# A change to a kernel

A Trainium2 kernel in raw Bass. Each change is traced through the code before it is run; then its result is given, and at the end why.

## The inputs

From the reference program:

~~~python
kernel_name = 'mk_flamingo_gated_d1_seqx_r8_10fcb5'
~~~

The reference program's inputs, by name, type and shape:

~~~text
x: float32 [16, 128, 128]
ctx_1024: float32 [16, 128, 128]
g_xattn: float32 [1]
g_ffn: float32 [1]
L0_xattn_wq_w: float32 [128, 128]
L0_xattn_wq_b: float32 [128]
L0_xattn_wk_w: float32 [128, 128]
L0_xattn_wk_b: float32 [128]
L0_xattn_wv_w: float32 [128, 128]
L0_xattn_wv_b: float32 [128]
L0_xattn_wo_w: float32 [128, 128]
L0_xattn_wo_b: float32 [128]
L0_ffn_gate_w: float32 [8, 128]
L0_ffn_gate_b: float32 [8]
L0_ffn_w1: float32 [8, 512, 128]
L0_ffn_b1: float32 [8, 512]
L0_ffn_w2: float32 [8, 128, 512]
L0_ffn_b2: float32 [8, 128]
~~~

## The kernel

This version passes the check below. Parts that the changes do not touch are left out, as marked.

~~~python
import concourse.bass as bass
from concourse import mybir
from contextlib import ExitStack
F32 = mybir.dt.float32
F16 = mybir.dt.float16
BF16 = mybir.dt.bfloat16
I32 = mybir.dt.int32
U32 = mybir.dt.uint32
ALU = mybir.AluOpType
ACT = mybir.ActivationFunctionType
AX = mybir.AxisListType
NB, T, D = 16, 128, 128
NTOK = NB * T
NH, DH = 16, 8
NG = 4
SLOT = 32
NE, HID = 8, 512
HC = HID // 128
NBLK = NTOK // 128 + NE - 1
CB = 4
NC = NB // CB
CT = CB * T
EPS = 1e-5
SCALE = float(DH) ** -0.5
VC = 2 * (DH + 1)
ROW = 2 * D + 8
W_W2, W_B1, W_B2 = HID, HID + HC * D, HID + HC * D + HC
WCOL = W_B2 + D
REGION = NTOK + 128
NROWS = NE * REGION + 128
C_ID = 0
C_W = C_ID + 128
C_GATE = C_W + 4 * D
# ... lines 34 to 41 left out
V_BV, V_BO, V_GB, V_GAIN = 0, D, 2 * D, 2 * D + NE
NVEC = V_GAIN + 2
def program(nc, x, ctxT, vecs, wexp, b2r, constf, consth, onesh, out):
    ctx = ExitStack()
    with ctx:
# ... lines 47 to 50 left out
        def sem(name):
            return ctx.enter_context(nc.semaphore(name))
        q_dram = nc.dram_tensor("q_stack", (NG, 4, DH, 3, NTOK), F16).ap()
        k_dram = nc.dram_tensor("k_stack", (NG, 4, SLOT, NTOK), F16).ap()
        sorted_dram = nc.dram_tensor("sorted_rows", (NROWS, ROW), F32).ap()
        x_sb = sb("x_sb", [128, NB, D])
        ctx_sb = sb("ctx_sb", [128, NTOK])
        vec_sb = sb("vec_sb", [128, NVEC])
# ... lines 59 to 62 left out
        ident = cf[:, C_ID:C_ID + 128]
        w_sb = cf[:, C_W:C_GATE].rearrange("p (n d) -> p n d", n=4)
        gate_sb = cf[:, C_GATE:C_GATE + NE]
        cols_sb = cf[:, C_COL:C_COL + 2]
        ident_h = ch[:, 0:128]
        before_h = ch[:, 128:256]
        ones_h = ch[:, 256:384]
# ... lines 70 to 75 left out
        q_part = sb("q_part", [128, 2, 2, CT], F16)
        k_part = sb("k_part", [128, 2, 2, CT], F16)
        v_sb = sb("v_sb", [128, NB, NH, VC], F16)
        q_st = sb("q_st", [128, NG, 4, NTOK], F16)
        k_st = sb("k_st", [128, NG, NTOK], F16)
        ones_row = sb("ones_row", [1, 128])
        mx = sb("mx", [128, 2, NH])
        mcol = sb("mcol", [128, 2, 32], F16)
        mT = sb("mT", [8, 2, NG, T], F16)
# ... lines 85 to 91 stand in the diff
        attn = sb("attn", [128, 2, D])
        attnT = sb("attnT", [128, 2, T])
        token_row = sb("token_row", [128, NB, ROW])
        stats2 = sb("stats2", [128, NB, 6])
        mv2 = sb("mv2", [128, NB, 2])
        ve2 = sb("ve2", [128, NB])
# ... lines 98 to 100 left out
        x2T = ctx_sb[:, 0:CT]
# ... lines 102 to 106 left out
        onehot_h = sb("onehot_h", [128, NB, NE], F16)
        base = sb("base", [128, NB, NE])
        wmax = sb("wmax", [128, NB])
        ones8 = sb("ones8", [128, NE])
        nbc = ctx_sb[:, CT:CT + NE * NB].rearrange("p (e j) -> p e j", e=NE)
        ble, bgone = (ctx_sb[:, n * CT:n * CT + NBLK * NE].rearrange("p (n e) -> p n e", n=NBLK) for n in (2, 3))
# ... lines 113 to 137 left out
        res = over_q(2, D)
        outb = over_q(OBUF, D)
        bankA = [ps(f"bankA{n}", [128, 512]) for n in range(2)]
        bankC = ps("bankC", [128, 4 * 512])
        bankU = ps("bankU", [128, 512])
        bankX = ps("bankX", [128, 512])
        bankC_ = [bankC[:, 512 * i:512 * i + 512] for i in range(4)]
        ld_const, ld_half, ld_vec, ld_exp, ld_b2 = (sem(n) for n in ("ld_const", "ld_half", "ld_vec", "ld_exp", "ld_b2"))
        ld_x = [sem(f"ld_x{c}") for c in range(NC)]
        ld_ctx = [sem(f"ld_ctx{c}") for c in range(NC)]
        q_zero = [sem(f"q_zero{c}") for c in range(NC)]
        ones_in_k, v_init, fill_done, ids_done = (sem(n) for n in ("ones_in_k", "v_init", "fill_done", "ids_done"))
# ... lines 150 to 157 stand in the diff
        k_ready = [sem(f"k_ready{c}") for c in range(NC)]
        tg_done, b2g_done = sem("tg_done"), sem("b2g_done")
        s1_mm, max_done, m_hi, m_lo, mT_mm, mT_ev = (
            sem(n) for n in ("s1_mm", "max_done", "m_hi", "m_lo", "mT_mm", "mT_ev"))
        m_ready = [sem(f"m_ready{n}") for n in range(4)]
        s2_mm, exp_done, lo_pool, lo_dve, pv_mm = (
            sem(n) for n in ("s2_mm", "exp_done", "lo_pool", "lo_dve", "pv_mm"))
        usum_done, rden_done, attn_done, attnT_mm, attnT_ev, wo_mm, x2_done = (
            sem(n) for n in ("usum_done", "rden_done", "attn_done", "attnT_mm", "attnT_ev", "wo_mm", "x2_done"))
        bn2, agg2, eps2, std2_done, rst2, nmr2_done, xn2_act, xn2_dve = (
            sem(n) for n in ("bn2", "agg2", "eps2", "std2_done", "rst2", "nmr2_done", "xn2_act", "xn2_dve"))
        x2T_mm, x2T_ev, gate_mm, gate_ev = (sem(n) for n in ("x2T_mm", "x2T_ev", "gate_mm", "gate_ev"))
        route, onehot_done, rank_mm, base_done, slot_done, count_mm, pad_rows, block_rows = (
            sem(n) for n in ("route", "onehot_done", "rank_mm", "base_done", "slot_done", "count_mm", "pad_rows", "block_rows"))
        scattered, spare_init, padded = (sem(n) for n in ("scattered", "spare_init", "padded"))
        blk_in = [sem(f"blk_in{n}") for n in range(NBUF)]
        w_in = [sem(f"w_in{n}") for n in range(WBUF)]
        bT_mm, bT_ev, h_mm, h_act, h_dve, y_mm, res_done, out_done = (
            sem(n) for n in ("bT_mm", "bT_ev", "h_mm", "h_act", "h_dve", "y_mm", "res_done", "out_done"))
        out_sent = [sem(f"out_sent{n}") for n in range(OBUF)]
        TOKS = [slice(c * CT, (c + 1) * CT) for c in range(NC)]
        xbank, kbank, vbank, qbank = bankU, *bankC_[0:3]
        S2_LAG = 3
# ... lines 181 to 191 stand in the diff
        def lo_count(b, n):
            return 2 * b + n + 1 if b < DRAIN else DRAIN + b + 1
        LAST = NB - CB
        def of_act(b):
            return b + 1 if b < LAST else LAST + (b - LAST) // 2 + 1
        def of_dve(b):
# ... lines 198 to 201 left out
        def pad_region(queue, first):
            queue.wait_ge(pad_rows, 1)
            queue.wait_ge(fill_done, 1)
# ... lines 205 to 208 left out
        def _(sp):
            def load_x(c):
                sp.dma_start(x_sb[:, c * CB:(c + 1) * CB, :],
                             x[c * CB:(c + 1) * CB].rearrange("b t d -> t b d")).then_inc(ld_x[c], 16)
            def load_ctx(c):
                sp.dma_start(ctx_sb[:, TOKS[c]], ctxT[:, TOKS[c]]).then_inc(ld_ctx[c], 16)
            load_x(0)
            sp.dma_start(cf[:], constf).then_inc(ld_const, 16)
            load_ctx(0)
# ... lines 218 to 227 stand in the diff
                    sp.dma_start(k_dram[:, :, n:3 * DH:3, TOKS[c]].rearrange("g i d t -> (g i) d t"),
                                 k_part[:, c % 2, part, :]).then_inc(k_written[c], 16)
            def write_q(c):
                q_rows = q_dram[:, :, :, :, TOKS[c]].rearrange("g i d n t -> (g i d) n t")
                sp.wait_ge(q_hi, c + 1)
                sp.dma_start(q_rows[:, 0], q_part[:, c % 2, 0, :]).then_inc(q_written[c], 16)
                sp.wait_ge(q_lo, c + 1)
                sp.dma_start(q_rows[:, 1:3], q_part[:, c % 2]).then_inc(q_written[c], 16)
            def read_k(c):
                sp.wait_ge(ones_in_k, 16 * NG)
# ... lines 238 to 240 left out
            def read_q(c):
                sp.wait_ge(q_zero[c], NG)
                sp.wait_ge(q_written[c], 32)
                for i in range(4):
                    sp.dma_start(q_st[SLOT * i:SLOT * i + 3 * DH, :, i, TOKS[c]],
                                 q_dram[:, i, :, :, TOKS[c]].rearrange("g d n t -> (d n) g t")).then_inc(q_ready[c], 16)
            def send_max(b):
# ... lines 248 to 250 left out
                for i in range(4):
                    sp.dma_start(q_st[SLOT * i + 3 * DH:SLOT * i + 3 * DH + 2, :, i, b * T:(b + 1) * T],
# ... lines 253 to 262 left out
            for b in range(NB):
# ... lines 264 to 272 left out
                elif b < 4 + NE:
                    e = b - 4
                    sp.dma_start(experts[:, e, 0:W_B2], wexp[e]).then_inc(ld_exp, 16)
                    if e == 0:
                        sp.dma_start(experts[:, :, W_B2:WCOL], b2r.partition_broadcast(128)).then_inc(ld_b2, 16)
                        sp.wait_ge(fill_done, 1)
# ... lines 279 to 310 left out
        def _(pool):
            pool.memset(q_st[:, NG - 1, :, TOKS[0]].bitcast(U32), 0).then_inc(q_zero[0], 1)
            pool.memset(v_sb[:, :, :, DH:DH + 1], 1.0).then_inc(v_init, 1)
            pool.memset(v_sb[:, :, :, VC - 1:VC], 0.0).then_inc(v_init, 1)
            pool.memset(fill[:], 1.0).then_inc(fill_done, 1)
            pool.memset(ones8[:], 1.0).then_inc(fill_done, 1)
            pool.memset(ones_row[:], 1.0).then_inc(fill_done, 1)
            def zero_q(c):
                for g in range(NG):
                    pool.memset(q_st[:, g, :, TOKS[c]].bitcast(U32), 0).then_inc(q_zero[c], 1)
            def norm1(c):
                pool.wait_ge(nmr1, c + 1)
                if c >= 2:
                    pool.wait_ge(xnT_mm, c - 1)
# ... lines 325 to 344 stand in the diff
                pool.wait_ge(exp_done, 2 * b + n + 1)
                if b >= 2:
                    pool.wait_ge(pv_mm, 4 * (b - 1))
                pool.tensor_tensor(prob_lo[:, b % 2, h0 * T:h1 * T], prob[:, b % 2, h0 * T:h1 * T],
                                   hi_of(prob[:, b % 2, h0 * T:h1 * T]), ALU.subtract).then_inc(lo_pool, 1)
            for b in range(NB):
# ... lines 351 to 355 left out
            pool.tensor_scalar(experts[:, :, W_B2:WCOL], experts[:, :, W_B2:WCOL],
                               tg[:, 1:2], 0.0, ALU.mult, ALU.add).then_inc(b2g_done, 1)
            pool.wait_ge(ids_done, 1)
            for b in range(NB):
# ... lines 360 to 363 left out
                pool.indirect_dma_start(sorted_dram, bass.IndirectOffsetOnAxis(ap=slot[:, b:b + 1], axis=0),
                                        token_row[:, b, :], None, bounds_check=NROWS - 1,
                                        oob_is_err=False).then_inc(scattered, 16)
            def residual_b2(k):
# ... lines 368 to 371 left out
                pool.tensor_tensor(res[:, k % 2, :], blk[:, k % NBUF, D:2 * D], wblk[:, k % WBUF, W_B2:WCOL],
                                   ALU.add).then_inc(res_done, 1)
            def send(k):
                pool.wait_ge(out_done, k + 1)
                pool.indirect_dma_start(out, bass.IndirectOffsetOnAxis(ap=blk[:, k % NBUF, 2 * D:2 * D + 1].bitcast(U32), axis=0),
# ... lines 377 to 387 left out
        def _(act):
            def std_x(c):
                act.wait_ge(eps1, c + 1)
                act.activation(std[:, c * CB:(c + 1) * CB], ve1[:, c * CB:(c + 1) * CB], ACT.Sqrt).then_inc(std1, 1)
            def k_hi_part(c):
                act.wait_ge(k_mm, c + 1)
                if c >= 2:
                    act.wait_ge(k_written[c - 2], 48)
                act.activation(k_part[:, c % 2, 0, :], kbank, ACT.Identity, bias=cols_sb[:, 1:2]).then_inc(k_hi, 1)
            def ev_xnT(c):
                act.wait_ge(xnT_mm, c + 1)
                if c >= 2:
# ... lines 400 to 408 stand in the diff
                    act.wait_ge(q_written[c - 2], 32)
                act.activation(q_part[:, c % 2, 0, :], qbank, ACT.Identity, bias=cols_sb[:, 0:1]).then_inc(q_hi, 1)
            std_x(0)
            act.wait_ge(ld_const, 16)
            k_hi_part(0)
            std_x(1)
            ev_xnT(0)
            q_hi_part(0)
            std_x(2)
            std_x(3)
            act.wait_ge(v_init, 2)
            v_hi_part(0)
            k_hi_part(1)
            ev_xnT(1)
            q_hi_part(1)
            v_hi_part(1)
            act.wait_ge(ld_vec, 16)
            act.activation(tg[:], vec_sb[:, V_GAIN:V_GAIN + 2], ACT.Tanh).then_inc(tg_done, 1)
            def exps(b, half):
                act.wait_ge(s2_mm, 4 * b + 2 * half + 2)
                if b >= 2:
                    act.wait_ge(pv_mm, 4 * (b - 1))
                s = slice(half * 1024, half * 1024 + 1024)
                act.activation(prob[:, b % 2, s], bankC[:, s], ACT.Exp, scale=SCALE).then_inc(exp_done, 1)
            def ev_mT(b):
# ... lines 434 to 436 left out
                act.activation(mT[:, b % 2].rearrange("p g t -> p (g t)"), bankX[0:8, 0:256].bitcast(F16), ACT.Copy).then_inc(mT_ev, 1)
            def ev_attnT(b):
# ... lines 439 to 441 left out
                act.activation(attnT[:, b % 2, :], bankX[:, 0:T], ACT.Copy).then_inc(attnT_ev, 1)
# ... lines 443 to 445 left out
            def norm2(n, batches):
                act.wait_ge(nmr2_done, n + 1)
                for b in batches:
                    act.activation(token_row[:, b, 0:D], token_row[:, b, D:2 * D], ACT.Identity,
                                   bias=nmr2[:, b:b + 1], scale=rstd2[:, b:b + 1]).then_inc(xn2_act, 1)
            def ev_x2T(c):
# ... lines 452 to 458 stand in the diff
                    k_hi_part(i + 2)
                if 0 <= i - 1 < NB:
                    ev_mT(i - 1)
                if i < 2:
                    ev_xnT(i + 2)
                    v_hi_part(i + 2)
                    q_hi_part(i + 2)
                if 0 <= i - S2_LAG < NB:
                    exps(i - S2_LAG, 0)
                if 0 <= i - OUT_LAG < NB:
                    ev_attnT(i - OUT_LAG)
                if 0 <= i - S2_LAG < NB:
                    exps(i - S2_LAG, 1)
                if i in NORM2:
                    std_x2(n, *NORM2[i])
                    n += 1
                if i - 1 in NORM2:
                    c0, c1 = NORM2[i - 1]
                    norm2(n - 1, range(c0 * CB, c1 * CB))
                if i in GATES:
                    ev_x2T(GATES[i])
            std_x2(n, NC - 1, NC)
            norm2(n, range(LAST, NB, 2))
            ev_x2T(NC - 1)
            pad_region(act, 1)
            def ev_bT(k):
# ... lines 485 to 487 left out
                act.activation(bT[:, k % 2, :], bankA[k % 2][:, 0:128], ACT.Copy).then_inc(bT_ev, 1)
            ev_bT(0)
            for k in range(NBLK):
# ... lines 491 to 496 left out
                for c in range(2):
                    act.activation(hT[:, k % 2, c, :], bankC_[2 * (k % 2)][:, c * 128:c * 128 + 128], ACT.Relu,
                                   bias=wblk[:, k % WBUF, W_B1 + c:W_B1 + c + 1]).then_inc(h_act, 1)
        @block.vector
        def _(dve):
# ... lines 502 to 507 left out
            for g in range(NG - 1):
                dve.memset(q_st[:, g, :, TOKS[0]].bitcast(U32), 0).then_inc(q_zero[0], 1)
            def stats_x(c):
                s = slice(c * CB, (c + 1) * CB)
                dve.wait_ge(ld_x[c], 16)
                for b in range(c * CB, (c + 1) * CB):
                    dve.bn_stats(stats[:, b, :], x_sb[:, b, :]).then_inc(bn1, 1)
                for b in range(c * CB, (c + 1) * CB):
                    dve.wait_ge(bn1, b + 1)
                    dve.bn_aggr(mv[:, b, :], stats[:, b, :]).then_inc(agg1, 1)
                dve.wait_ge(agg1, CB * (c + 1))
                dve.tensor_scalar(ve1[:, s], mv[:, s, 1], EPS, None, ALU.add).then_inc(eps1, 1)
            def k_lo_part(c):
# ... lines 521 to 532 stand in the diff
                                         ALU.add, ALU.subtract).then_inc(q_lo, 1)
            stats_x(0)
            scale1(0)
            dve.wait_ge(nmr1, 1)
            for b in range(CB):
                dve.tensor_scalar(xn[:, 0, b, :], x_sb[:, b, :], rstd[:, b:b + 1], nmr[:, b:b + 1],
                                  ALU.mult, ALU.add).then_inc(xn_dve, 1)
            stats_x(1)
# ... lines 541 to 556 stand in the diff
                dve.wait_ge(s1_mm, 4 * b + g + 1)
                if b >= 2 and g == 0:
                    dve.wait_ge(m_lo, b - 1)
                dve.tensor_reduce(mx[:, b % 2, 4 * g:4 * g + 4], bankA[g % 2][:].rearrange("p (i s) -> p i s", i=4),
                                  axis=AX.X, op=ALU.max).then_inc(max_done, 1)
            def max_parts(b, n):
                m = mx[:, b % 2, :].rearrange("p (g i) -> p g i", g=NG)
                c = mcol[:, b % 2, :].rearrange("p (g i n) -> p g i n", g=NG, n=2)
                if n == 0:
                    dve.wait_ge(max_done, 4 * b + 4)
# ... lines 567 to 569 left out
                else:
                    dve.wait_ge(m_hi, b + 1)
                    dve.scalar_tensor_tensor(c[:, :, :, 1], m, -1.0, c[:, :, :, 0], ALU.mult, ALU.subtract).then_inc(m_lo, 1)
            def lo_part(b):
                s = slice(lo_heads(b) * T, NH * T)
                dve.wait_ge(exp_done, 2 * b + 2)
                if b >= 2:
                    dve.wait_ge(pv_mm, 4 * (b - 1))
                dve.tensor_tensor(prob_lo[:, b % 2, s], prob[:, b % 2, s], hi_of(prob[:, b % 2, s]),
                                  ALU.subtract).then_inc(lo_dve, 1)
            def sum_parts(b):
# ... lines 581 to 583 left out
                u = bankU[:, 0:NH * VC].rearrange("p (h n c) -> p h c n", h=NH, n=2)
                dve.tensor_reduce(usum[:], u, axis=AX.X, op=ALU.add).then_inc(usum_done, 1)
            def invert(b):
                dve.wait_ge(usum_done, b + 1)
                dve.reciprocal(rden[:], usum[:, :, DH]).then_inc(rden_done, 1)
            def normalise(b):
# ... lines 590 to 592 left out
                dve.tensor_tensor(attn[:, b % 2, :].rearrange("p (h d) -> p h d", h=NH), usum[:, :, 0:DH],
                                  rden[:].unsqueeze(2).to_broadcast([128, NH, DH]), ALU.mult).then_inc(attn_done, 1)
            def residual(b):
                dve.wait_ge(wo_mm, b + 1)
                if b == 0:
                    dve.wait_ge(tg_done, 1)
                dve.scalar_tensor_tensor(token_row[:, b, D:2 * D], bankX[:, 128:256], tg[:, 0:1], x_sb[:, b, :],
                                         ALU.mult, ALU.add).then_inc(x2_done, 1)
            def stats_x2(b):
                dve.wait_ge(x2_done, b + 1)
                dve.bn_stats(stats2[:, b, :], token_row[:, b, D:2 * D]).then_inc(bn2, 1)
            def aggr_x2(b):
                dve.wait_ge(bn2, b + 1)
                dve.bn_aggr(mv2[:, b, :], stats2[:, b, :]).then_inc(agg2, 1)
            def eps_x2(c0, c1):
                dve.wait_ge(agg2, c1 * CB)
                dve.tensor_scalar(ve2[:, c0 * CB:c1 * CB], mv2[:, c0 * CB:c1 * CB, 1], EPS, None, ALU.add).then_inc(eps2, 1)
            def scale_x2(n, c0, c1):
                s = slice(c0 * CB, c1 * CB)
                dve.wait_ge(std2_done, n + 1)
                dve.reciprocal(rstd2[:, s], std2[:, s]).then_inc(rst2, 1)
                dve.wait_ge(rst2, n + 1)
# ... lines 615 to 623 stand in the diff
                steps[0] += 1
                ins.then_inc(route, 1)
                dve.wait_ge(route, steps[0])
            def choose(c):
                s = slice(c * CB, (c + 1) * CB)
                def wide(a):
                    return a.unsqueeze(2).to_broadcast([128, CB, NE])
                dve.wait_ge(gate_ev, c + 1)
                step(dve.tensor_reduce(lmax[:, s], logit[:, s], axis=AX.X, op=ALU.max))
                step(dve.tensor_tensor(isbest[:, s], logit[:, s], wide(lmax[:, s]), ALU.is_equal))
                step(dve.tensor_tensor(wgt[:, s], isbest[:, s], cf[:, C_E:C_E + NE].unsqueeze(1).to_broadcast([128, CB, NE]),
                                       ALU.mult))
                step(dve.tensor_reduce(wmax[:, s], wgt[:, s], axis=AX.X, op=ALU.max))
                dve.tensor_tensor(onehot_h[:, s], wgt[:, s], wide(wmax[:, s]), ALU.is_equal).then_inc(onehot_done, 1)
            def place(c):
# ... lines 639 to 646 stand in the diff
                step(dve.tensor_reduce(slotf[:, s], picked[:, s], axis=AX.X, op=ALU.add))
                dve.tensor_copy(slot[:, s], slotf[:, s]).then_inc(slot_done, 1)
            n = 0
            for i in range(ROUNDS):
# ... lines 651 to 656 stand in the diff
                    rowmax(i, 0)
                if out_b >= 0:
                    invert(out_b)
                if 0 <= i - 1 < NB:
                    max_parts(i - 1, 1)
                if now:
                    rowmax(i, 1)
                if i < 2:
# ... lines 665 to 671 stand in the diff
                    n += 1
# ... lines 673 to 706 stand in the diff
            dve.tensor_tensor(steer[:, 2 * NBLK:], bankU[:, 0:NE], cf[:, C_REG:C_REG + NE], ALU.add).then_inc(pad_rows, 1)
            place(NC - 1)
            dve.wait_ge(fill_done, 2)
            step(dve.tensor_tensor(nbc, bankU[:, 0:NE].unsqueeze(2).to_broadcast([128, NE, NB]),
                                   cf[:, C_J:C_J + NE * NB].rearrange("p (e j) -> p e j", e=NE), ALU.is_gt))
            step(dve.tensor_reduce(nblk[:], nbc, axis=AX.X, op=ALU.add))
            step(dve.tensor_tensor_scan(bend[:], ones8[:], nblk[:], 0.0, ALU.mult, ALU.add))
            step(dve.tensor_tensor(ble, bend[:].unsqueeze(1).to_broadcast([128, NBLK, NE]),
                                   cf[:, C_B:C_B + NBLK * NE].rearrange("p (n e) -> p n e", n=NBLK), ALU.is_le))
            step(dve.tensor_tensor(bgone, ble, nblk[:].unsqueeze(1).to_broadcast([128, NBLK, NE]), ALU.mult))
            step(dve.tensor_reduce(bexpf[:], ble, axis=AX.X, op=ALU.add))
            step(dve.tensor_reduce(bgonef[:], bgone, axis=AX.X, op=ALU.add))
            step(dve.scalar_tensor_tensor(bwithin[:], bgonef[:], -128.0, cf[:, C_B128:C_B128 + NBLK], ALU.mult, ALU.add))
            step(dve.scalar_tensor_tensor(browf[:], bexpf[:], float(REGION), bwithin[:], ALU.mult, ALU.add))
            dve.tensor_scalar(steer[:, 0:NBLK], bexpf[:], float(NE - 1), None, ALU.min).then_inc(block_rows, 1)
            dve.tensor_scalar(steer[:, NBLK:2 * NBLK], browf[:], float(NE * REGION), None, ALU.min).then_inc(block_rows, 1)
            def relu(k):
# ... lines 724 to 727 left out
                for c in range(2, 4):
                    dve.tensor_scalar(hT[:, k % 2, c, :], bankC_[2 * (k % 2) + 1][:, (c - 2) * 128:(c - 1) * 128],
                                      wblk[:, k % WBUF, W_B1 + c:W_B1 + c + 1], 0.0, ALU.add, ALU.max).then_inc(h_dve, 1)
            def finish(k):
# ... lines 732 to 735 left out
                dve.scalar_tensor_tensor(outb[:, k % OBUF, :], [bankU, bankX][k % 2][:, 0:D], tg[:, 1:2], res[:, k % 2, :],
                                         ALU.mult, ALU.add).then_inc(out_done, 1)
# ... lines 738 to 743 left out
        def _(pe):
            pe.wait_ge(ld_const, 16)
            def project_k(c):
                pe.wait_ge(ld_ctx[c], 16)
                if c:
                    pe.wait_ge(k_lo, c)
                pe.matmul(kbank, w_sb[:, 1, :], ctx_sb[:, TOKS[c]], start=True, stop=True).then_inc(k_mm, 1)
            def transpose_x(c):
                if c:
                    pe.wait_ge(xn_pool, CB * c)
                    pe.wait_ge(xnT_ev, c)
                else:
                    pe.wait_ge(xn_dve, CB)
                for j in range(CB):
                    ins = pe.transpose(xbank[:, j * T:(j + 1) * T], xn[:, c % 2, j, :], ident)
# ... lines 759 to 769 stand in the diff
                if c:
                    pe.wait_ge(q_lo, c)
                pe.matmul(qbank, w_sb[:, 0, :], xnT[:, c % 2, :], start=True, stop=True).then_inc(q_mm, 1)
            for c in range(2):
                project_k(c)
# ... lines 775 to 777 left out
            def scores(b, g):
                if b or g >= 2:
                    pe.wait_ge(max_done, 4 * b + g - 1)
                if g == 0:
                    pe.wait_ge(k_ready[b // CB], 16)
                    pe.wait_ge(q_ready[b // CB], 64)
                for i in range(4):
                    ins = pe.matmul(bankA[g % 2][:, i * T:(i + 1) * T], q_st[:, g, i, b * T:(b + 1) * T],
                                    k_st[:, g, b * T:(b + 1) * T], start=True, stop=True)
                ins.then_inc(s1_mm, 1)
            def shifted(b, g):
                if g == 0:
                    pe.wait_ge(m_ready[b % 4], 64 * (b // 4 + 1))
# ... lines 791 to 797 stand in the diff
                    pe.wait_ge(q_lo, NC)
                pe.matmul(bankC_[g].rearrange("p (i t) -> p i t", i=4), k_st[:, g, b * T:(b + 1) * T],
                          q_st[:, g, :, b * T:(b + 1) * T], start=True, stop=True).then_inc(s2_mm, 1)
            def times_v(b, g):
                if g == 0:
                    pe.wait_ge(usum_done, b) if b else pe.wait_ge(xnT_ev, NC)
                if g % 2 == 0:
                    pe.wait_ge(exp_done, 2 * b + 1 + g // 2)
                if g == 0 or (g == 2 and b < DRAIN):
                    pe.wait_ge(lo_pool, lo_count(b, g // 2))
                if g == (3 if b < DRAIN else 2):
                    pe.wait_ge(lo_dve, b + 1)
                for h in range(4 * g, 4 * g + 4):
                    u = bankU[:, h * VC:(h + 1) * VC]
                    s = slice(h * T, (h + 1) * T)
# ... lines 813 to 822 stand in the diff
                pe.wait_ge(ld_half, 16)
                if i > OUT_LAG:
# ... lines 825 to 831 stand in the diff
                ins.then_inc(mT_mm, 1)
            def attn_T(b):
                i = b + OUT_LAG
                pe.wait_ge(attn_done, b + 1)
# ... lines 836 to 952 stand in the diff
                    pe.wait_ge(bT_ev, k - 1)
                else:
                    pe.wait_ge(gate_ev, NC)
                pe.transpose(bankA[k % 2][:, 0:128], blk[:, k % NBUF, 0:D], ident).then_inc(bT_mm, 1)
            def hidden(k):
# ... lines 958 to 962 left out
                else:
                    pe.wait_ge(base_done, NC)
                for half in range(2):
                    for c in range(2):
                        ins = pe.matmul(bankC_[2 * (k % 2) + half][:, c * 128:(c + 1) * 128],
                                        wblk[:, k % WBUF, (2 * half + c) * 128:(2 * half + c + 1) * 128], bT[:, k % 2, :],
                                        start=True, stop=True)
                    ins.then_inc(h_mm, 1)
            def down(k):
# ... lines 972 to 977 left out
                for c in range(HC):
                    ins = pe.matmul([bankU, bankX][k % 2][:, 0:D], hT[:, k % 2, c, :],
                                    wblk[:, k % WBUF, W_W2 + c * D:W_W2 + (c + 1) * D], start=(c == 0), stop=(c == HC - 1))
                ins.then_inc(y_mm, 1)
# ... lines 982 to 989 left out
def kernel(x, ctx_1024, g_xattn, g_ffn, L0_xattn_wq_w, L0_xattn_wq_b, L0_xattn_wk_w, L0_xattn_wk_b, L0_xattn_wv_w,
# ... lines 991 to 995 left out
    a = {n: np.asarray(v) for n, v in dict(
        x=x, ctx=ctx_1024, gx=g_xattn, gf=g_ffn, wq=L0_xattn_wq_w, wk=L0_xattn_wk_w, wv=L0_xattn_wv_w, wo=L0_xattn_wo_w,
        bq=L0_xattn_wq_b, bk=L0_xattn_wk_b, bv=L0_xattn_wv_b, bo=L0_xattn_wo_b, gw=L0_ffn_gate_w, gb=L0_ffn_gate_b,
        w1=L0_ffn_w1, b1=L0_ffn_b1, w2=L0_ffn_w2, b2=L0_ffn_b2).items()}
# ... lines 1000 to 1002 left out
    constf[:, C_W:C_GATE] = np.concatenate([a[n].T for n in ("wq", "wk", "wv", "wo")], 1)
    constf[:, C_GATE:C_COL] = a["gw"].T
# ... lines 1005 to 1013 left out
    ins = {
        "x": a["x"],
        "ctxT": a["ctx"].transpose(2, 0, 1).reshape(D, NTOK),
        "vecs": np.concatenate([a[n] for n in ("bv", "bo", "gb", "gx", "gf")]),
        "wexp": np.concatenate([
            a["w1"].transpose(0, 2, 1),
            a["w2"].transpose(0, 2, 1).reshape(NE, HC, 128, D).transpose(0, 2, 1, 3).reshape(NE, 128, HC * D),
# ... lines 1021 to 1024 left out
        "onesh": np.ones((NG, 4, DH, NTOK), np.float16),
    }
    ins = {n: np.ascontiguousarray(v) for n, v in ins.items()}
    nc = bacc.Bacc("TRN2", target_bir_lowering=False, num_devices=1)
    aps = {n: nc.dram_tensor("in_" + n, v.shape, mybir.dt.from_np(v.dtype), kind="ExternalInput").ap() for n, v in ins.items()}
    out = nc.dram_tensor("out", (NTOK, D), F32, kind="ExternalOutput").ap()
    program(nc, **aps, out=out)
    r = run_bass_kernel_spmd(nc, [{"in_" + n: v for n, v in ins.items()}], core_ids=[0])
    return r.results[0]["out"].reshape(NB, T, D)
~~~

## The check

Each version is built for the chip and then run in the instruction-level simulator with its race detector on. The run must end, and the outputs must be finite and agree with the reference within bounds. A version can fail by a data race, a semaphore race, a deadlock, NaN or inf, wrong values, a read of memory that it has not written, or a refusal by the build. The simulator fills memory that was never written with NaN and refuses most reads of bytes that still belong to an earlier tile.

## Change 1, to the kernel above

~~~diff
--- before.py
+++ after.py
@@ -85,7 +85,6 @@
         prob = sb("prob", [128, 2, NH * T])
         xn = prob[:, 0, 0:2 * CT].rearrange("p (n b d) -> p n b d", n=2, b=CB)
         xnT = prob[:, 0, 2 * CT:4 * CT].rearrange("p (n t) -> p n t", n=2)
-        v32 = prob[:, 1, 0:2 * CT].rearrange("p (n b d) -> p n b d", n=2, b=CB)
         prob_lo = sb("prob_lo", [128, 2, NH * T], F16)
         usum = sb("usum", [128, NH, DH + 1])
         rden = sb("rden", [128, NH])
@@ -150,8 +149,8 @@
         bn1, agg1, eps1, std1, rst1, nmr1, xn_dve, xn_pool = (
             sem(n) for n in ("bn1", "agg1", "eps1", "std1", "rst1", "nmr1", "xn_dve", "xn_pool"))
         xnT_mm, xnT_ev, q_mm, k_mm, v_mm = (sem(n) for n in ("xnT_mm", "xnT_ev", "q_mm", "k_mm", "v_mm"))
-        q_hi, q_lo, k_hi, k_lo, v_32, v_hi, v_lo = (
-            sem(n) for n in ("q_hi", "q_lo", "k_hi", "k_lo", "v_32", "v_hi", "v_lo"))
+        q_hi, q_lo, k_hi, k_lo, v_hi, v_lo = (
+            sem(n) for n in ("q_hi", "q_lo", "k_hi", "k_lo", "v_hi", "v_lo"))
         q_written = [sem(f"q_written{c}") for c in range(NC)]
         k_written = [sem(f"k_written{c}") for c in range(NC)]
         q_ready = [sem(f"q_ready{c}") for c in range(NC)]
@@ -181,11 +180,8 @@
         PV_LAG = 4
         OUT_LAG = 5
         ROUNDS = NB + OUT_LAG
-        NORM2 = {13: (0, 2), 17: (2, 3)}
-        GATES = {15: 0, 16: 1, 18: 2}
-        X_CHUNKS = 2
-        def ended(i, lag):
-            return sum(r + lag < i for r, c in GATES.items() if c < X_CHUNKS)
+        NORM2 = {13: (0, 2), NB: (2, 3)}
+        GATES = {NB: 0, NB + 1: 1, NB + 2: 2}
         DRAIN = NB - PV_LAG
         def lo_heads(b):
             return 14 if b < DRAIN else 8
@@ -218,10 +214,10 @@
             load_x(1)
             sp.dma_start(vec_sb[:], vecs.partition_broadcast(128)).then_inc(ld_vec, 16)
             load_ctx(1)
+            load_x(2)
+            load_x(3)
             for g in range(NG):
                 sp.dma_start(k_dram[g, :, 3 * DH:SLOT], onesh[g]).then_inc(ones_in_k, 16)
-            load_x(2)
-            load_x(3)
             def write_k(c):
                 for n, part, made in ((0, 0, k_hi), (2, 0, k_hi), (1, 1, k_lo)):
                     sp.wait_ge(made, c + 1)
@@ -325,20 +321,11 @@
                 for b in range(c * CB, (c + 1) * CB):
                     pool.tensor_scalar(xn[:, c % 2, b % CB, :], x_sb[:, b, :], rstd[:, b:b + 1], nmr[:, b:b + 1],
                                        ALU.mult, ALU.add).then_inc(xn_pool, 1)
-            def v_lo_part(c):
-                pool.wait_ge(v_hi, c + 1)
-                pool.tensor_tensor(v_sb[:, c * CB:(c + 1) * CB, :, DH + 1:VC - 1],
-                                   v32[:, c % 2].rearrange("p b (h d) -> p b h d", h=NH),
-                                   v_sb[:, c * CB:(c + 1) * CB, :, 0:DH], ALU.subtract).then_inc(v_lo, 1)
             norm1(1)
-            v_lo_part(0)
             zero_q(1)
             norm1(2)
             norm1(3)
-            v_lo_part(1)
             zero_q(2)
-            v_lo_part(2)
-            v_lo_part(3)
             zero_q(3)
             def lo_part(b, n):
                 h0, h1 = ((0, 8), (8, lo_heads(b)))[n]
@@ -400,9 +387,9 @@
                     act.wait_ge(q_mm, c - 1)
                 act.activation(xnT[:, c % 2, :], xbank[:], ACT.Copy).then_inc(xnT_ev, 1)
             def v_hi_part(c):
-                act.wait_ge(v_32, c + 1)
+                act.wait_ge(v_mm, c + 1)
                 act.activation(v_sb[:, c * CB:(c + 1) * CB, :, 0:DH],
-                               v32[:, c % 2].rearrange("p b (h d) -> p b h d", h=NH), ACT.Copy).then_inc(v_hi, 1)
+                               vbank.rearrange("p (b h d) -> p b h d", b=CB, h=NH), ACT.Copy).then_inc(v_hi, 1)
             def q_hi_part(c):
                 act.wait_ge(q_mm, c + 1)
                 if c >= 2:
@@ -452,7 +439,7 @@
                 act.wait_ge(x2T_mm, c + 1)
                 if c >= 1:
                     act.wait_ge(gate_mm, c)
-                act.activation(x2T, bankX[:] if c < X_CHUNKS else bankA[0][:], ACT.Copy).then_inc(x2T_ev, 1)
+                act.activation(x2T, bankA[0][:], ACT.Copy).then_inc(x2T_ev, 1)
             n = 0
             for i in range(ROUNDS):
                 if i < 2:
@@ -521,12 +508,13 @@
                 dve.wait_ge(k_hi, c + 1)
                 dve.scalar_tensor_tensor(k_part[:, c % 2, 1, :], kbank, cols_sb[:, 1:2], k_part[:, c % 2, 0, :],
                                          ALU.add, ALU.subtract).then_inc(k_lo, 1)
-            def v_part(c):
-                dve.wait_ge(v_mm, c + 1)
-                if c >= 2:
-                    dve.wait_ge(v_lo, c - 1)
-                dve.tensor_tensor(v32[:, c % 2], vbank.rearrange("p (b n) -> p b n", b=CB),
-                                  vec_sb[:, V_BV:V_BV + D].unsqueeze(1).to_broadcast([128, CB, D]), ALU.add).then_inc(v_32, 1)
+            def v_lo_part(c):
+                dve.wait_ge(v_hi, c + 1)
+                if c == 0:
+                    dve.wait_ge(v_init, 2)
+                dve.tensor_tensor(v_sb[:, c * CB:(c + 1) * CB, :, DH + 1:VC - 1],
+                                  vbank.rearrange("p (b h d) -> p b h d", b=CB, h=NH),
+                                  v_sb[:, c * CB:(c + 1) * CB, :, 0:DH], ALU.subtract).then_inc(v_lo, 1)
             def q_lo_part(c):
                 dve.wait_ge(q_hi, c + 1)
                 dve.scalar_tensor_tensor(q_part[:, c % 2, 1, :], qbank, cols_sb[:, 0:1], q_part[:, c % 2, 0, :],
@@ -541,16 +529,15 @@
             dve.wait_ge(ld_const, 16)
             k_lo_part(0)
             scale1(1)
+            stats_x(2)
             q_lo_part(0)
-            dve.wait_ge(ld_vec, 16)
-            v_part(0)
-            stats_x(2)
+            v_lo_part(0)
             scale1(2)
             stats_x(3)
             scale1(3)
             k_lo_part(1)
             q_lo_part(1)
-            v_part(1)
+            v_lo_part(1)
             dve.tensor_copy(token_row[:, :, 2 * D:ROW].bitcast(I32),
                             cf[:, C_TOK:C_TOK + NB].unsqueeze(2).to_broadcast([128, NB, ROW - 2 * D])).then_inc(ids_done, 1)
             def rowmax(b, g):
@@ -615,9 +602,8 @@
                 dve.scalar_tensor_tensor(nmr2[:, s], mv2[:, s, 0], -1.0, rstd2[:, s], ALU.mult, ALU.mult).then_inc(nmr2_done, 1)
             def ev_gate(c):
                 dve.wait_ge(gate_mm, c + 1)
-                bank = bankX if c < X_CHUNKS else bankA[1]
                 dve.tensor_tensor(logit[:, c * CB:(c + 1) * CB, :],
-                                  bank[:, 0:CB * NE].rearrange("p (b e) -> p b e", b=CB),
+                                  bankA[1][:, 0:CB * NE].rearrange("p (b e) -> p b e", b=CB),
                                   vec_sb[:, V_GB:V_GB + NE].unsqueeze(1).to_broadcast([128, CB, NE]), ALU.add).then_inc(gate_ev, 1)
             steps = [0]
             def step(ins):
@@ -639,8 +625,7 @@
                 s = slice(c * CB, (c + 1) * CB)
                 dve.wait_ge(onehot_done, c + 1)
                 dve.wait_ge(rank_mm, c + 1)
-                bank = bankX if c < X_CHUNKS else bankC_[0]
-                dve.tensor_tensor(base[:, s], bank[:, 0:CB * NE].rearrange("p (b e) -> p b e", b=CB),
+                dve.tensor_tensor(base[:, s], bankA[1][:, 0:CB * NE].rearrange("p (b e) -> p b e", b=CB),
                                   cf[:, C_REG:C_REG + NE].unsqueeze(1).to_broadcast([128, CB, NE]), ALU.add).then_inc(base_done, 1)
                 dve.wait_ge(base_done, c + 1)
                 step(dve.tensor_tensor(picked[:, s], base[:, s], onehot_h[:, s], ALU.mult))
@@ -651,6 +636,8 @@
                 now, out_b = i < NB, i - OUT_LAG
                 if out_b >= 0:
                     sum_parts(out_b)
+                if 1 <= out_b <= NB - OUT_LAG:
+                    residual(out_b - 1)
                 if 0 <= i - 1 < NB:
                     max_parts(i - 1, 0)
                 if now:
@@ -665,7 +652,7 @@
                     k_lo_part(i + 2)
                 if out_b >= 0:
                     normalise(out_b)
-                if out_b >= 1:
+                if 1 <= out_b <= NB - OUT_LAG:
                     stats_x2(out_b - 1)
                 if i - 1 in NORM2:
                     scale_x2(n, *NORM2[i - 1])
@@ -673,34 +660,32 @@
                 if now:
                     rowmax(i, 2)
                 if i < 2:
-                    v_part(i + 2)
+                    v_lo_part(i + 2)
                 if 0 <= i - PV_LAG < NB:
                     lo_part(i - PV_LAG)
-                if out_b >= 1:
+                if 1 <= out_b <= NB - OUT_LAG:
                     aggr_x2(out_b - 1)
                 if now:
                     rowmax(i, 3)
                 if i < 2:
                     q_lo_part(i + 2)
-                if out_b >= 0:
+                if not now:
                     residual(out_b)
+                    stats_x2(out_b)
+                    aggr_x2(out_b)
                 if i in NORM2:
                     eps_x2(*NORM2[i])
+                if i - 2 in GATES:
+                    place(GATES[i - 2])
                 if i - 1 in GATES:
                     ev_gate(GATES[i - 1])
-                if i - 2 in GATES:
-                    choose(GATES[i - 2])
-                if i - 3 in GATES:
-                    place(GATES[i - 3])
-            stats_x2(NB - 1)
-            aggr_x2(NB - 1)
+                    choose(GATES[i - 1])
             eps_x2(NC - 1, NC)
             scale_x2(n, NC - 1, NC)
             dve.wait_ge(nmr2_done, n + 1)
             for b in range(LAST + 1, NB, 2):
                 dve.tensor_scalar(token_row[:, b, 0:D], token_row[:, b, D:2 * D], rstd2[:, b:b + 1], nmr2[:, b:b + 1],
                                   ALU.mult, ALU.add).then_inc(xn2_dve, 1)
-            place(NC - 2)
             ev_gate(NC - 1)
             choose(NC - 1)
             dve.wait_ge(count_mm, 1)
@@ -759,11 +744,15 @@
                 ins.then_inc(xnT_mm, 1)
             def project_v(c):
                 if c:
-                    pe.wait_ge(v_32, c)
+                    pe.wait_ge(v_lo, c)
+                else:
+                    pe.wait_ge(fill_done, 3)
+                    pe.wait_ge(ld_vec, 16)
                 for j in range(CB):
                     b = c * CB + j
+                    pe.matmul(vbank[:, j * D:(j + 1) * D], ones_row[:], vec_sb[0:1, V_BV:V_BV + D], start=True, stop=False)
                     ins = pe.matmul(vbank[:, j * D:(j + 1) * D], ctx_sb[:, b * T:(b + 1) * T], w_sb[:, 2, :],
-                                    start=True, stop=True)
+                                    start=False, stop=True)
                 ins.then_inc(v_mm, 1)
             def project_q(c):
                 pe.wait_ge(xnT_ev, c + 1)
@@ -791,7 +780,6 @@
                 if b >= 1 and g % 2 == 0:
                     pe.wait_ge(exp_done, 2 * b - 1 + g // 2)
                 if b == 0 and g == 0:
-                    pe.wait_ge(v_32, NC)
                     pe.wait_ge(k_lo, NC)
                     pe.wait_ge(v_lo, NC)
                     pe.wait_ge(v_hi, NC)
@@ -813,10 +801,6 @@
                     pe.matmul(u, hi_of(prob[:, b % 2, s]), v_sb[:, b, h, :], start=True, stop=False)
                     ins = pe.matmul(u, prob_lo[:, b % 2, s], v_sb[:, b, h, :], start=False, stop=True)
                 ins.then_inc(pv_mm, 1)
-            def bank_x_free(i):
-                for read, n in ((x2T_ev, ended(i, 0)), (gate_ev, ended(i, 1)), (base_done, ended(i, 3))):
-                    if n:
-                        pe.wait_ge(read, n)
             def max_T(b):
                 i = b + 1
                 pe.wait_ge(m_lo, b + 1)
@@ -825,7 +809,6 @@
                     pe.wait_ge(x2_done, i - OUT_LAG)
                 elif b:
                     pe.wait_ge(mT_ev, b)
-                bank_x_free(i)
                 for g in range(NG):
                     ins = pe.transpose(bankX[0:8, g * T // 2:(g + 1) * T // 2].bitcast(F16),
                                        mcol[:, b % 2, 8 * g:8 * g + 8], ident_h)
@@ -836,117 +819,103 @@
                 pe.wait_ge(mT_ev, min(NB, i))
                 if b:
                     pe.wait_ge(x2_done, b)
-                bank_x_free(i)
                 pe.transpose(bankX[:, 0:T], attn[:, b % 2, :], ident).then_inc(attnT_mm, 1)
             def times_wo(b):
                 pe.wait_ge(attnT_ev, b + 1)
-                if b == 0:
-                    pe.wait_ge(fill_done, 3)
-                    pe.wait_ge(ld_vec, 16)
                 pe.matmul(bankX[:, 128:256], ones_row[:], vec_sb[0:1, V_BO:V_BO + D], start=True, stop=False)
                 pe.matmul(bankX[:, 128:256], attnT[:, b % 2, :], w_sb[:, 3, :], start=False, stop=True).then_inc(wo_mm, 1)
-            def x2_T(c, x2s):
-                if c < X_CHUNKS:
-                    bank = bankX
-                    pe.wait_ge(x2_done, x2s)
-                    if c:
-                        pe.wait_ge(gate_ev, c)
-                else:
-                    bank = bankA[0]
-                    pe.wait_ge(max_done, 4 * NB)
+            def x2_T(c):
+                pe.wait_ge(max_done, 4 * NB)
+                if c:
                     pe.wait_ge(x2T_ev, c)
                 for j in range(CB):
                     b = c * CB + j
                     pe.wait_ge(xn2_act, of_act(b))
                     if of_dve(b):
                         pe.wait_ge(xn2_dve, of_dve(b))
-                    ins = pe.transpose(bank[:, j * T:(j + 1) * T], token_row[:, b, 0:D], ident)
+                    ins = pe.transpose(bankA[0][:, j * T:(j + 1) * T], token_row[:, b, 0:D], ident)
                 ins.then_inc(x2T_mm, 1)
-            def gate(c, x2s):
-                if c < X_CHUNKS:
-                    bank = bankX
-                    pe.wait_ge(x2_done, x2s)
-                else:
-                    bank = bankA[1]
+            def gate(c):
+                if c:
                     pe.wait_ge(gate_ev, c)
+                    pe.wait_ge(base_done, c)
                 pe.wait_ge(x2T_ev, c + 1)
                 for j in range(CB):
-                    ins = pe.matmul(bank[:, j * NE:(j + 1) * NE], x2T[:, j * T:(j + 1) * T], gate_sb, start=True, stop=True)
+                    ins = pe.matmul(bankA[1][:, j * NE:(j + 1) * NE], x2T[:, j * T:(j + 1) * T], gate_sb, start=True, stop=True)
                 ins.then_inc(gate_mm, 1)
-            def rank(c, x2s):
+            def rank(c):
                 pe.wait_ge(onehot_done, c + 1)
-                if c < X_CHUNKS:
-                    bank = bankX
-                    pe.wait_ge(x2_done, x2s)
-                else:
-                    bank = bankC_[0]
-                    pe.wait_ge(exp_done, 2 * NB)
-                    pe.wait_ge(base_done, c)
                 own = onehot_h[:, c * CB:(c + 1) * CB, :].rearrange("p b e -> p (b e)")
-                pe.matmul(bank[:, 0:CB * NE], before_h, own, start=True, stop=False)
+                pe.matmul(bankA[1][:, 0:CB * NE], before_h, own, start=True, stop=False)
                 for j in range(c * CB):
-                    pe.matmul(bank[:, 0:CB * NE], ones_h, onehot_h[:, j, :].unsqueeze(1).to_broadcast([128, CB, NE]),
+                    pe.matmul(bankA[1][:, 0:CB * NE], ones_h, onehot_h[:, j, :].unsqueeze(1).to_broadcast([128, CB, NE]),
                               start=False, stop=False)
                 for j in range(1, CB):
-                    ins = pe.matmul(bank[:, j * NE:CB * NE], ones_h, own[:, 0:(CB - j) * NE], start=False, stop=(j == CB - 1))
+                    ins = pe.matmul(bankA[1][:, j * NE:CB * NE], ones_h, own[:, 0:(CB - j) * NE], start=False, stop=(j == CB - 1))
                 ins.then_inc(rank_mm, 1)
-            for i in range(ROUNDS):
-                now, s2_b, pv_b, out_b = i < NB, i - S2_LAG, i - PV_LAG, i - OUT_LAG
-                shift, use_v, out_now = 0 <= s2_b < NB, 0 <= pv_b < NB, 0 <= out_b < NB
-                if now:
-                    scores(i, 0)
-                if shift:
+            for i in range(NB):
+                s2_b, pv_b, out_b = i - S2_LAG, i - PV_LAG, i - OUT_LAG
+                scores(i, 0)
+                if s2_b >= 0:
                     shifted(s2_b, 0)
                 if i < 2:
                     project_k(i + 2)
-                if now:
-                    scores(i, 1)
-                if 0 <= i - 1 < NB:
+                scores(i, 1)
+                if i >= 1:
                     max_T(i - 1)
                 if i < 2:
                     transpose_x(i + 2)
-                if shift:
+                if s2_b >= 0:
                     shifted(s2_b, 1)
-                if use_v:
+                if pv_b >= 0:
                     times_v(pv_b, 0)
-                if now:
-                    scores(i, 2)
-                if shift:
+                scores(i, 2)
+                if s2_b >= 0:
                     shifted(s2_b, 2)
-                if use_v:
+                if pv_b >= 0:
                     times_v(pv_b, 1)
-                if out_now:
+                if out_b >= 0:
                     attn_T(out_b)
                 if i < 2:
                     project_v(i + 2)
-                if now:
-                    scores(i, 3)
+                scores(i, 3)
                 if i < 2:
                     project_q(i + 2)
-                if use_v:
+                if pv_b >= 0:
                     times_v(pv_b, 2)
-                if out_now:
+                if out_b >= 0:
                     times_wo(out_b)
-                if shift:
+                if s2_b >= 0:
                     shifted(s2_b, 3)
-                if use_v:
+                if pv_b >= 0:
                     times_v(pv_b, 3)
-                x2s = i - OUT_LAG + 1
+            for i in range(NB, ROUNDS):
+                s2_b, pv_b, out_b = i - S2_LAG, i - PV_LAG, i - OUT_LAG
+                if s2_b < NB:
+                    for g in range(NG):
+                        shifted(s2_b, g)
+                if i == NB:
+                    max_T(i - 1)
+                attn_T(out_b)
+                for g in range(NG):
+                    if pv_b < NB:
+                        times_v(pv_b, g)
+                    if g == 1:
+                        times_wo(out_b)
+                if i - 2 in GATES:
+                    rank(GATES[i - 2])
                 if i - 1 in GATES:
-                    gate(GATES[i - 1], x2s)
-                if i - 3 in GATES:
-                    rank(GATES[i - 3], x2s)
+                    gate(GATES[i - 1])
                 if i in GATES:
-                    x2_T(GATES[i], x2s)
-            rank(NC - 2, NB)
-            x2_T(NC - 1, NB)
-            gate(NC - 1, NB)
+                    x2_T(GATES[i])
+            x2_T(NC - 1)
+            gate(NC - 1)
             pe.wait_ge(onehot_done, NC)
             pe.wait_ge(usum_done, NB)
             for b in range(NB):
                 ins = pe.matmul(bankU[:, 0:NE], ones_h, onehot_h[:, b, :], start=(b == 0), stop=(b == NB - 1))
             ins.then_inc(count_mm, 1)
-            rank(NC - 1, NB)
+            rank(NC - 1)
             def block_T(k):
                 pe.wait_ge(blk_in[k % NBUF], 16 * (k // NBUF + 1))
                 if k >= 2:
~~~

### Trace

1. The hunks, in order.
 - `v32`, a view of `prob[:, 1]`, is removed, and so is semaphore `v_32`.
 - `NORM2` becomes `{13: (0, 2), NB: (2, 3)}` and `GATES` becomes `{16: 0, 17: 1, 18: 2}`. `X_CHUNKS` and `ended` go.
 - SP issues `load_x(2)` and `load_x(3)` before the `onesh` loads.
 - Pool loses `v_lo_part`.
 - ACT: `v_hi_part` waits on `v_mm` and reads `vbank` (PSUM). `ev_x2T` reads only `bankA[0]`.
 - DVE: `v_part` is replaced by `v_lo_part`, which reads `vbank` and `v_sb`. In the prologue `stats_x(2)` moves ahead of `q_lo_part(0)`, and `v_lo_part(0)` stands before `scale1(2)` and `stats_x(3)`.
 - DVE: `ev_gate` and `place` read `bankA[1]`. `residual`, `stats_x2`, `aggr_x2`, `choose` and `place` are rescheduled.
 - PE: `project_v` adds a bias matmul and waits on `v_lo`, `fill_done` and `ld_vec`. `bank_x_free` goes. Gate and rank use `bankA[1]`, and the round loop is split.

2. Are the new operands legal? `xbank, kbank, vbank, qbank = bankU, *bankC_[0:3]` makes `vbank` equal to `bankC_[1]`. ACT and DVE may read PSUM. The DVE subtraction takes one PSUM tensor and one SBUF tensor, within the Trainium skill's PSUM page limit of one PSUM tensor input per Vector instruction. The Pool version had to read SBUF, and it is gone. The bias matmul has K=1, with `ones_row[:]` [1,128] and `vec_sb[0:1, V_BV:V_BV + D]` [1,128], output 128x128 fp32. Legal.

3. Does the four-part accumulation in `vbank` hold? For each j, `start=True` is followed directly by `start=False, stop=True` on the same columns. The next j's start clears written-bits of the whole bank but not data, and the earlier group is already complete. The sums stand. `ones_row` is Pool's third `fill_done` increment, covered by `pe.wait_ge(fill_done, 3)`; `vec_sb` is covered by `pe.wait_ge(ld_vec, 16)`.

4. Is `vbank` rewritten too early? `project_v(c)` waits `pe.wait_ge(v_lo, c)`, and `v_lo_part(c - 1)` first did `dve.wait_ge(v_hi, c)`, so both readers are finished. ACT and DVE do not overlap on that bank for one chunk, since the second waits for the first. This closes.

5. Can the prologue make progress across ACT and DVE? The new edge is `dve.wait_ge(v_hi, c + 1)`: for c = 0, DVE stops until `v_hi` is 1. The only producer is `v_hi_part(0)` on ACT. The ACT order, untouched by the diff, is:
 `std_x(0)`, `act.wait_ge(ld_const, 16)`, `k_hi_part(0)`, `std_x(1)`, `ev_xnT(0)`, `q_hi_part(0)`, `std_x(2)`, `std_x(3)`, `act.wait_ge(v_init, 2)`, `v_hi_part(0)`.
 So `v_hi_part(0)` follows `std_x(3)`, which begins `act.wait_ge(eps1, c + 1)`: with c = 3, `eps1 >= 4`.

6. What is `eps1` when DVE reaches `v_lo_part(0)`? One increment comes from each `stats_x`, at `...ALU.add).then_inc(eps1, 1)`. The new DVE order is `stats_x(0)`, `scale1(0)`, the `xn_dve` work, `stats_x(1)`, the wait on `ld_const`, `k_lo_part(0)`, `scale1(1)`, `stats_x(2)`, `q_lo_part(0)`, `v_lo_part(0)`, `scale1(2)`, `stats_x(3)`. At `v_lo_part(0)` three `stats_x` have run, so `eps1` = 3.
 ACT: `std_x(2)` needs 3 and passes; `std_x(3)` needs 4 and stops.
 DVE: `v_lo_part(0)` needs `v_hi` = 1 and stops. The fourth increment is in `stats_x(3)`, two calls behind it on the same queue.

7. Could anything else supply the fourth `eps1`? `scale1` stands in left-out lines, but its part is to produce `rst1` and `nmr1` from `std1`; the only printed `then_inc(eps1, 1)` is in `stats_x`. An extra increment from `scale1` would let `std_x` read `ve1` columns before they are written. ACT and DVE queues are strict FIFO by the Trainium skill's TensorE page, so neither engine steps past its blocked wait. The cycle is `v_lo_part(0)` -> `v_hi_part(0)` -> `std_x(3)` -> `stats_x(3)` -> `v_lo_part(0)`.

8. Why did the earlier order move? Before, `v_part(0)` waited on `v_mm`, which PE supplies without ACT passing `std_x(3)`; then `stats_x(2)` and `stats_x(3)` followed freely, while the `v_hi` wait sat on Pool. Moving `stats_x(2)` up serves `std_x(2)` only. The finding depends on no timing.

9. Does anything fail before that point? Until then the changed work is the earlier x loads, `stats_x(2)` behind `dve.wait_ge(ld_x[c], 16)`, and `project_v(0)`. The exact PE prologue order is in left-out lines, but `project_v(0)` has its own waits. No earlier fault appears.

10. The later rounds, briefly. At i = 16, out_b = 11: `residual(10)` runs, then `residual(11)` under `if not now`, so each batch gets one residual and `x2_done` stays in order. `eps_x2(2, 3)` at 16 needs `agg2` 12, and `aggr_x2(10)` and `aggr_x2(11)` have been issued. For `bankA[1]`: at i = 18 PE does `rank(0)` and then `gate(1)` behind `pe.wait_ge(base_done, c)`, while DVE does `place(0)` and then `ev_gate(1)`. At i = 19 the pair is `rank(1)`, `gate(2)` against `place(1)`, `ev_gate(2)`. After the loop `gate(3)` waits for base 3, which `place(2)` gives at i = 20. These close.

11. Weighing: the bank sharing and bias accumulation hold. The one fault is the cycle of steps 5 to 7, met in the prologue on every schedule: DVE waits for `v_hi` 1, ACT waits for `eps1` 4. PE, Pool and SP then starve behind them. The forecast is a deadlock before the first attention round completes.

Verdict before the run: it deadlocks (chance of passing: 2 in 100).

### Result

The version deadlocked.

~~~text
DeadlockException: Deadlock detected!
simulate(): machine quiescent with 6 timeline(s) still parked — deadlock:
  Core 0: ACT waits for DVE, DVE waits for ACT.
  Core 0: ACT is stuck at I-1470 (Activation, kernel.py:378): eps1 (Sem123) is 3 and must be >= 4. DVE I-2051 (TensorScalarPtr, kernel.py:506) would add 1, but comes 12 instructions after I-2031, where DVE is stuck.
  Core 0: DVE is stuck at I-2031 (EventSemaphore, just before kernel.py:515): v_hi (Sem138) is 0 and must be >= 1. ACT I-1473 (Activation, kernel.py:391) would add 1, but comes 2 instructions after I-1470, where ACT is stuck; 3 more instructions would add to it.
  Core 0: PL is stuck at I-1082 (EventSemaphore, just before kernel.py:322): nmr1 (Sem126) is 2 and must be >= 3. DVE I-2036 (TensorScalarPtr, kernel.py:494) would add 1, but comes 3 instructions after I-2031, where DVE is stuck; 1 more instruction would add to it.
  Core 0: PE is stuck at I-2924 (EventSemaphore, just before kernel.py:761): xnT_ev (Sem130) is 1 and must be >= 2. ACT I-1477 (Activation, kernel.py:388) would add 1, but comes 4 instructions after I-1470, where ACT is stuck; 2 more instructions would add to it.
  Core 0: SP is stuck at I-87 (DMACopy, kernel.py:224): k_hi (Sem136) is 1 and must be >= 2. ACT I-1475 (Activation, kernel.py:383) would add 1, but comes 3 instructions after I-1470, where ACT is stuck; 2 more instructions would add to it.
~~~

## Trying a fix

Steps 5 to 7 found this cycle: DVE waits for `v_hi` 1 while ACT waits for `eps1` 4 and holds 3. With ACT's order unchanged, `stats_x(3)` must precede the blocking DVE wait. Moving `v_lo_part(0)` behind it is local and leaves ACT's order unchanged.

~~~diff
--- before.py
+++ after.py
@@ -532,7 +532,7 @@
             stats_x(2)
             q_lo_part(0)
-            v_lo_part(0)
             scale1(2)
             stats_x(3)
+            v_lo_part(0)
             scale1(3)
             k_lo_part(1)
~~~

`stats_x(3)` now supplies `eps1` 4 before DVE waits for `v_hi`, so `std_x(3)` and then `v_hi_part(0)` can run. `scale1(2)` likely needs only `std_x(2)`, which has its three counts. `project_v(1)` gets `v_lo` 1 later, but nothing that releases it depends on it. The risk is a later fault hidden until now, chiefly in the reuse of `bankA[1]` or `bankX`; the printed waits there appear to close, so a pass is expected. Chance of passing: 88 in 100.

The patched version passed the check.

The run confirms that the cycle is gone, and the check found no second fault; the patched version was not run on a chip. The patch cures the fault. It gives up the early place of `v_lo_part(0)`, ahead of `scale1(2)` and `stats_x(3)`, so `project_v(1)` is released later in DVE's order. Moving `std_x(3)` below `v_hi_part(0)` on ACT would also break this cycle by the printed orders. What the forecast says of `scale1(2)`, and of what releases `project_v(1)`, rested partly on left-out lines.

## Why change 1 failed

A wait on an in-order queue must not stand ahead of work that the awaited engine needs before its own increment. The rule is in the code, with the Trainium skill's strict FIFO queues for ScalarE and VectorE. Before the change, DVE's `v_part(0)` waited on `v_mm`, which PE supplies, and the wait on `v_hi` stood on Pool, so DVE reached `stats_x(3)`. A chip would hang on the same waits (not run).

The trace in hindsight. The forecast was right, and steps 5 and 6 decided it. Step 7 partly rested on the left-out body of `scale1`; the message settles that doubt, since it places the next increment of `eps1`, I-2051, 12 instructions behind DVE's stuck wait. Step 9 rested on the unprinted PE prologue order; the result shows PE stopped at `xnT_ev`, starved by ACT. The trace named no second fault. The later rounds of step 10 were not reached in the failing run; the patched version runs them with the same lines and passes.

To carry over. When a step that waits on another engine moves onto an in-order queue, list both engines' orders and check that nothing the other engine needs before its increment is produced behind the new wait.
